# A change to a kernel

A Trainium2 kernel in raw Bass. Each change is traced through the code before it is run; then its result is given, and at the end why.

## The inputs

From the reference program:

~~~python
kernel_name = 'mk_prb_d1_jaxref_r8_8b841f'
~~~

The reference program's inputs, by name, type and shape:

~~~text
L0_attn_x: float32 [4, 1024, 128]
L0_attn_W_in: float32 [128, 128]
L0_attn_Kx: float32 [64, 1, 3]
L0_attn_Kz: float32 [64, 1, 3]
L0_attn_W_xproj: float32 [24, 64]
L0_attn_W_dt: float32 [64, 8]
L0_attn_b_dt: float32 [64]
L0_attn_A_log: float32 [64, 8]
L0_attn_D: float32 [64]
L0_attn_W_out: float32 [128, 128]
L0_ffn_w12: float32 [8, 512, 128]
L0_ffn_w3: float32 [8, 128, 256]
L0_ffn_gate_w: float32 [8, 128]
~~~

## The kernel

This version passes the check below. Parts that the changes do not touch are left out, as marked.

~~~python
from contextlib import ExitStack
import concourse.bass as bass
from concourse import mybir
ALU = mybir.AluOpType
ACT = mybir.ActivationFunctionType
AX_X = mybir.AxisListType.X
F32 = mybir.dt.float32
F32R = mybir.dt.float32r
P = 128
GROUP = 512
TILES = GROUP // P
LN_EPS = 1e-5
CLIP_MIN = 1e-4
A_MIN = 1e-4
PRE_MAX = 20.0
LOWEST = -3.0e38
GATE_STEPS = 16
RSTD_STEPS = 5
MARGIN_STEP = 8
class Stage:
    def __init__(self, sem, per, base=0):
        self.sem, self.per, self.base = sem, per, base
    def at(self, window, done):
        return window * self.per + (self.base + done)
def mixer_moe_kernel(nc, x, w_in_t, conv_taps, wx_bc_t, wx_dt, w_dt_t, b_dt, a_log, d_skip, w_out_y, w_out_yz,
                     w12_t, w3_t, gate_t, select, ident, rank_key, out):
    BATCHES, L, D = x.shape
    GROUPS = L // GROUP
    EXPERTS, H2 = w12_t.shape[1:]
    HB = H2 // 2 // P
    UNITS = EXPERTS
    HALVES = HB
    INNER = w_out_yz.shape[0] // 2
    NJ = a_log.shape[1]
    DTR = wx_dt.shape[0]
    DSTATE = wx_bc_t.shape[1] // 2
    assert D == P and 2 * INNER == P and GROUPS == 2 and HB == 2
    x_v = x.rearrange("b (g t p) d -> b g p t d", g=GROUPS, p=P)
    out_v = out.rearrange("b (g t p) d -> b g p t d", g=GROUPS, p=P)
    with ExitStack() as ctx:
        def sb(name, shape, dt=F32):
            return ctx.enter_context(nc.sbuf_tensor(name, shape, dt))
        def stage(name, per, base=0):
            return Stage(ctx.enter_context(nc.semaphore(name)), per, base)
        def event(name):
            return ctx.enter_context(nc.semaphore(name))
# ... lines 47 to 51 left out
        win_hi = sb("win_hi", [P, P], F32R)
        win_lo = sb("win_lo", [P, P], F32R)
# ... lines 54 to 79 left out
        x_sb = [sb(f"x_sb{s}", [P, TILES, D]) for s in range(2)]
        xt_hi = [sb(f"xt_hi{s}", [P, GROUP], F32R) for s in range(2)]
        xt_lo = [sb(f"xt_lo{s}", [P, GROUP], F32R) for s in range(2)]
        gates = [sb(f"gates{s}", [P, TILES, EXPERTS]) for s in range(2)]
        h_in = [sb(f"h_in{s}", [P, GROUP + 2]) for s in range(2)]
        acc = [sb(f"acc{s}", [P, TILES, D]) for s in range(2)]
        bn = sb("bn", [P, TILES, 6])
# ... lines 87 to 94 left out
        score = sb("score", [P, TILES, EXPERTS])
# ... lines 96 to 112 left out
        bc = sb("bc", [P, GROUP])
# ... lines 114 to 120 left out
        mix = sb("mix", [P, TILES, D])
        h_ps = [ctx.enter_context(nc.psum_tensor(f"h_ps{a}", [P, 2, GROUP], F32)) for a in range(2)]
        y_ps = [ctx.enter_context(nc.psum_tensor(f"y_ps{s}", [P, TILES, D], F32)) for s in range(2)]
        s_ps = [ctx.enter_context(nc.psum_tensor(f"s_ps{s}", [P, GROUP], F32)) for s in range(2)]
        small_loaded = event("small_loaded")
        late_loaded = event("late_loaded")
        w12_loaded = [event(f"w12_loaded{e}") for e in range(EXPERTS)]
        w3_loaded = event("w3_loaded")
        x_loaded = [event(f"x_loaded{s}") for s in range(2)]
        consts_set = event("consts_set")
        win_hi_done = event("win_hi_done")
        win_lo_done = event("win_lo_done")
# ... lines 133 to 137 left out
        w_comb_full = event("w_comb_full")
        wp_done = event("wp_done")
        w_out_done = event("w_out_done")
        bn_done = stage("bn_done", TILES, TILES)
        rstd_step = stage("rstd_step", RSTD_STEPS, RSTD_STEPS)
        xn_done = stage("xn_done", TILES, TILES)
        xt_full = stage("xt_full", 1, 1)
        xt_hi_done = stage("xt_hi_done", 1, 1)
        xt_lo_done = stage("xt_lo_done", 1, 1)
        score_full = stage("score_full", 1, 1)
        h_in_full = stage("h_in_full", 1, 1)
        h_in_done = stage("h_in_done", 1, 1)
        gate_stepped = stage("gate_stepped", GATE_STEPS, GATE_STEPS)
        lean_done = stage("lean_done", 1, 1)
        h_full = stage("h_full", UNITS * HALVES)
        silu_done = stage("silu_done", UNITS * HALVES)
        hid_done = stage("hid_done", UNITS * HALVES, 2)
        y_full = stage("y_full", UNITS, 2)
        gated_done = stage("gated_done", UNITS, 2)
        acc_done = stage("acc_done", UNITS + 1, 2)
# ... lines 158 to 161 left out
        bc_tanh_done = stage("bc_tanh_done", 1)
# ... lines 163 to 169 left out
        bx_done = stage("bx_done", NJ)
# ... lines 171 to 174 left out
        mix_full = stage("mix_full", 1)
        mix_done = stage("mix_done", 1, 1)
        block = ctx.enter_context(nc.Block())
        USES = ["xt", "score", "h_in", "proj"] + [f"bc{n}" for n in range(2 * NJ)] + ["mix"]
        def bank(g, use):
            return s_ps[(g * len(USES) + USES.index(use)) % 2]
        comb_ps = bank(-1, "proj")
        def flat(t):
            return t[:, :, :].rearrange("p t d -> p (t d)")
        SMALL = ((id_sb, ident), (win_f, w_in_t), (gate_f, gate_t), (key_sb, rank_key))
        LATE = ((sel_f, select), (taps, conv_taps), (wx_dt_sb, wx_dt), (w_dt_sb, w_dt_t), (b_dt_sb, b_dt),
                (a_in, a_log), (d_sb, d_skip), (wy_in, w_out_y), (wyz_in, w_out_yz), (wx_bc_sb, wx_bc_t))
        @block.sync
        def _(sp):
# ... lines 189 to 191 left out
            sp.dma_start(w12_f[:, 0, :], w12_t[:, 0, :]).then_inc(w12_loaded[0], 16)
            for dst, src in LATE:
                sp.dma_start(dst[:], src).then_inc(late_loaded, 16)
            for e in range(1, EXPERTS):
                sp.dma_start(w12_f[:, e, :], w12_t[:, e, :]).then_inc(w12_loaded[e], 16)
            sp.dma_start(x_sb[1][:, :, :], x_v[0, 1]).then_inc(x_loaded[1], 16)
            sp.dma_start(w3_sb[:, :, :, :], w3_t).then_inc(w3_loaded, 16)
            with sp.Fori(0, BATCHES) as i:
                for g in range(GROUPS):
                    w = i * GROUPS + g
                    sp.wait_ge(acc_done.sem, acc_done.at(w, 1))
                    sp.dma_start(x_sb[g][:, :, :], x_v[(i + 1) % BATCHES, g]).then_inc(x_loaded[g], 16)
                    sp.wait_ge(acc_done.sem, acc_done.at(w, UNITS + 1))
                    sp.dma_start(out_v[i, g], acc[g][:, :, :]).then_inc(out_stored[g], 16)
            for g in range(GROUPS):
                sp.wait_ge(out_stored[g], 16 * (BATCHES + 1))
                sp.wait_ge(x_loaded[g], 16 * (BATCHES + 1))
        @block.gpsimd
        def _(pool):
            for st in (hid_done, y_full, gated_done, acc_done, mix_done):
                pool.sem_inc(st.sem, st.base)
            for s in range(2):
                pool.sem_inc(out_stored[s], 16)
            nc.gpsimd.memset(wp[:, :], 0.0).then_inc(consts_set, 1)
            nc.gpsimd.memset(power[:, :], -0.5).then_inc(consts_set, 1)
            nc.gpsimd.memset(quarter[:, :], 0.25).then_inc(consts_set, 1)
            nc.gpsimd.memset(h_in[0][:, 0:1], 0.0).then_inc(consts_set, 1)
# ... lines 219 to 233 left out
                nc.gpsimd.tensor_tensor(var_eps[:, :], square_sum[:, :], gap_sq[:, :], ALU.add).then_inc(rstd_step.sem, 1)
                pool.wait_ge(rstd_step.sem, rstd_step.at(w, 4))
                nc.gpsimd.tensor_tensor(rstd[:, :], var_eps[:, :], power[:, :], ALU.pow).then_inc(rstd_step.sem, 1)
            inverse_deviation(-1)
            with pool.Fori(0, BATCHES) as i:
                for g in range(GROUPS):
                    w = i * GROUPS + g
# ... lines 241 to 248 left out
                    def sum_pair(p):
                        pool.wait_ge(c_state_done.sem, c_state_done.at(w, 2 * p + 2))
                        nc.gpsimd.tensor_tensor(bx[2 * p][:, :], bx[2 * p][:, :], bx[2 * p + 1][:, :],
                                                ALU.add).then_inc(state_sum_step.sem, 1)
                    inverse_deviation(w)
                    for u in range(UNITS):
                        add_expert(u)
                        if u == 5:
                            sum_pair(0)
                        if u == 6:
                            sum_pair(1)
                            pool.wait_ge(state_sum_step.sem, state_sum_step.at(w, 2))
                            nc.gpsimd.tensor_tensor(bx[0][:, :], bx[0][:, :], bx[2][:, :], ALU.add).then_inc(state_sum_step.sem, 1)
                    pool.wait_ge(mix_done.sem, mix_done.at(w, 1))
                    pool.wait_ge(acc_done.sem, acc_done.at(w, UNITS))
                    nc.gpsimd.tensor_tensor(flat(acc[g]), flat(acc[g]), flat(mix), ALU.add).then_inc(acc_done.sem, 1)
        @block.scalar
        def _(act):
            def keep_xt_hi(w, slot, ps):
                act.wait_ge(xt_full.sem, xt_full.at(w, 1))
                nc.scalar.copy(xt_hi[slot][:, :], ps[:, :]).then_inc(xt_hi_done.sem, 1)
            def keep_h_in(w, slot, ps, halo):
                act.wait_ge(h_in_full.sem, h_in_full.at(w, 1))
                last = nc.scalar.copy(h_in[slot][:, 1:GROUP + 1], ps[:, :])
# ... lines 273 to 276 left out
            def lean_to_best(w):
                act.wait_ge(gate_stepped.sem, gate_stepped.at(w, MARGIN_STEP + 1))
                nc.scalar.activation(lean[:, :], margin[:, :], ACT.Tanh, scale=0.5).then_inc(lean_done.sem, 1)
            keep_xt_hi(-1, 0, bank(-1, "xt"))
            act.wait_ge(small_loaded, 16 * len(SMALL))
            nc.scalar.copy(win_hi[:, :], win_f[:, :])
            nc.scalar.copy(gate_hi[:, :], gate_f[:, :]).then_inc(win_hi_done, 1)
            act.wait_ge(w12_loaded[0], 16)
            nc.scalar.copy(w12_hi[:, 0, :], w12_f[:, 0, :]).then_inc(w12_hi_done, 1)
            keep_h_in(-1, 0, bank(-1, "h_in"), False)
            act.wait_ge(late_loaded, 16 * len(LATE))
            nc.scalar.copy(sel_r[INNER:P, :, :], sel_f[INNER:P, :, :]).then_inc(sel_done, 1)
            act.wait_ge(consts_set, 1)
# ... lines 290 to 299 left out
            for e in range(1, EXPERTS):
                act.wait_ge(w12_loaded[e], 16)
                nc.scalar.copy(w12_hi[:, e, :], w12_f[:, e, :]).then_inc(w12_hi_done, 1)
            lean_to_best(-1)
            with act.Fori(0, BATCHES) as i:
                for g in range(GROUPS):
                    w = i * GROUPS + g
                    def silu(u, a):
                        act.wait_ge(h_full.sem, h_full.at(w, HALVES * u + a + 1))
                        nc.scalar.activation(g_sb[a][:, :], h_ps[a][:, 0, :], ACT.Silu).then_inc(silu_done.sem, 1)
# ... lines 310 to 314 left out
                    def bc_tanh():
                        act.wait_ge(proj_full.sem, proj_full.at(w, 1))
                        nc.scalar.activation(bc[INNER:P, :], bank(g, "proj")[INNER:P, :], ACT.Tanh).then_inc(bc_tanh_done.sem, 1)
# ... lines 318 to 326 left out
                            nc.scalar.activation(decay[j][:, :], delta[:, :], ACT.Exp, scale=a_neg[:, j:j + 1]).then_inc(decay_done.sem, 1)
                    for u in range(UNITS):
                        silu(u, 0)
                        if u == 1:
                            keep_xt_hi(w, 1 - g, bank(g, "xt"))
                        silu(u, 1)
                        if u == 1:
                            keep_h_in(w, 1 - g, bank(g, "h_in"), g == 0)
                        if u == 2:
                            conv_silu()
                        if u == 3:
                            bc_tanh()
                            nc.scalar.preload_act_table_set("natural_log_exp_and_others")
                            softplus()
                            decay_exp()
                            nc.scalar.preload_act_table_set("silu_and_others")
                        if u == 6:
                            lean_to_best(w)
        @block.vector
        def _(dve):
            def statistics(w, slot, loads):
                dve.wait_ge(x_loaded[slot], loads * 16)
                for t in range(TILES):
                    nc.vector.bn_stats(bn[:, t, :], x_sb[slot][:, t, :]).then_inc(bn_done.sem, 1)
            def normalise(w, slot):
                dve.wait_ge(rstd_step.sem, rstd_step.at(w, RSTD_STEPS))
                for t in range(TILES):
                    nc.vector.tensor_scalar(xn[:, t, :], x_sb[slot][:, t, :], mean[:, t:t + 1], rstd[:, t:t + 1],
                                            ALU.subtract, ALU.mult).then_inc(xn_done.sem, 1)
            def keep_xt_lo(w, slot, ps):
                dve.wait_ge(xt_hi_done.sem, xt_hi_done.at(w, 1))
                nc.vector.tensor_tensor(xt_lo[slot][:, :], ps[:, :], xt_hi[slot][:, :].bitcast(F32), ALU.subtract).then_inc(xt_lo_done.sem, 1)
            def wide(t):
                return t[:, :].unsqueeze(2).to_broadcast([P, TILES, EXPERTS])
            def gate_step(w, slot, ps, n):
# ... lines 362 to 390 left out
                elif n > 0 and m == 4:
                    last = nc.vector.tensor_tensor(one_hot[k][:, :, :], keyed[k][:, :, :], wide(key_max[k]), ALU.is_equal)
                last.then_inc(gate_stepped.sem, 1)
            statistics(-1, 0, 1)
            normalise(-1, 0)
            keep_xt_lo(-1, 0, bank(-1, "xt"))
            dve.wait_ge(win_hi_done, 1)
            nc.vector.tensor_tensor(win_lo[:, :], win_f[:, :], win_hi[:, :].bitcast(F32), ALU.subtract)
            nc.vector.tensor_tensor(gate_lo[:, :], gate_f[:, :], gate_hi[:, :].bitcast(F32), ALU.subtract).then_inc(win_lo_done, 1)
            dve.wait_ge(w12_hi_done, 1)
            nc.vector.tensor_tensor(w12_lo[:, 0, :], w12_f[:, 0, :], w12_hi[:, 0, :].bitcast(F32), ALU.subtract).then_inc(w12_lo_done, 1)
            gate_step(-1, 0, bank(-1, "score"), 0)
            dve.wait_ge(late_loaded, 16 * len(LATE))
            nc.vector.scalar_tensor_tensor(out=a_abs[:, :], in0=a_in[:, :], scalar=-1.0, in1=a_in[:, :],
                                           op0=ALU.mult, op1=ALU.max).then_inc(a_dve_step, 1)
# ... lines 406 to 413 left out
            for e in range(1, EXPERTS):
                dve.wait_ge(w12_hi_done, e + 1)
                nc.vector.tensor_tensor(w12_lo[:, e, :], w12_f[:, e, :], w12_hi[:, e, :].bitcast(F32), ALU.subtract).then_inc(w12_lo_done, 1)
                for n in range(2 * e - 1, 2 * e + 1):
                    gate_step(-1, 0, bank(-1, "score"), n)
            for n in range(2 * EXPERTS - 1, GATE_STEPS):
                gate_step(-1, 0, bank(-1, "score"), n)
            with dve.Fori(0, BATCHES) as i:
                for g in range(GROUPS):
                    w = i * GROUPS + g
                    def product(u, a):
                        dve.wait_ge(silu_done.sem, silu_done.at(w, HALVES * u + a + 1))
                        dve.wait_ge(y_full.sem, y_full.at(w, u - 1))
                        nc.vector.tensor_tensor(hid[u % 2][a][:, :], h_ps[a][:, 1, :], g_sb[a][:, :], ALU.mult).then_inc(hid_done.sem, 1)
                    def gate(u):
                        dve.wait_ge(y_full.sem, y_full.at(w, u + 1))
                        dve.wait_ge(acc_done.sem, acc_done.at(w, u - 1 if u > 1 else u - 2))
                        if u == 0:
                            dve.wait_ge(gate_stepped.sem, gate_stepped.at(w - 1, GATE_STEPS))
                        nc.vector.tensor_tensor(gated[u % 2][:, :, :], y_ps[u % 2][:, :, :],
                                                gates[g][:, :, u].unsqueeze(2).to_broadcast([P, TILES, D]), ALU.mult).then_inc(gated_done.sem, 1)
                    def convolve():
                        dve.wait_ge(h_in_done.sem, h_in_done.at(w, 1))
                        nc.vector.tensor_scalar(conv[:, :], h_in[g][:, 0:GROUP], taps[:, 0:1], None, ALU.mult).then_inc(conv_stepped.sem, 1)
                        for k in range(1, 3):
                            dve.wait_ge(conv_stepped.sem, conv_stepped.at(w, k))
                            nc.vector.scalar_tensor_tensor(out=conv[:, :], in0=h_in[g][:, k:k + GROUP], scalar=taps[:, k:k + 1],
                                                           in1=conv[:, :], op0=ALU.mult, op1=ALU.add).then_inc(conv_stepped.sem, 1)
                    def keep_pre():
                        dve.wait_ge(proj_full.sem, proj_full.at(w, 1))
                        nc.vector.tensor_scalar(pre[:, :], bank(g, "proj")[0:INNER, :], b_dt_sb[:, 0:1], PRE_MAX,
                                                ALU.add, ALU.min).then_inc(pre_done.sem, 1)
# ... lines 446 to 456 left out
                    def clip_delta():
                        dve.wait_ge(softplus_step.sem, softplus_step.at(w, 3))
                        nc.vector.tensor_scalar(delta[:, :], delta[:, :], CLIP_MIN, 1.0, ALU.max, ALU.min).then_inc(delta_done.sem, 1)
                    def clip_decay(j):
                        dve.wait_ge(decay_done.sem, decay_done.at(w, j + 1))
                        nc.vector.tensor_scalar(decay[j][:, :], decay[j][:, :], CLIP_MIN, 1.0, ALU.max, ALU.min).then_inc(clip_done.sem, 1)
# ... lines 463 to 467 left out
                    def scan(j):
                        dve.wait_ge(drive_done.sem, drive_done.at(w, j + 1))
                        first = 0.0 if g == 0 else state[0][j][:, GROUP - 1:GROUP]
                        nc.vector.tensor_tensor_scan(state[g][j][:, :], decay[j][:, :], bx[j][:, :], first, ALU.mult, ALU.add).then_inc(scan_done.sem, 1)
# ... lines 472 to 475 left out
                    def keep_mix():
                        dve.wait_ge(mix_full.sem, mix_full.at(w, 1))
                        nc.vector.tensor_copy(flat(mix), bank(g, "mix")[:, :]).then_inc(mix_done.sem, 1)
                    def next_gate(first, end):
                        for n in range(first, end):
                            gate_step(w, 1 - g, bank(g, "score"), n)
                    statistics(w, 1 - g, i + 1 + g)
                    for u in range(UNITS):
                        product(u, 0)
                        if u == 5:
                            negative_drive(0)
                            b_times_x(2)
                            scan(0)
                        if u == 6:
                            c_times_state(0)
                            scan(2)
                        if u == 7:
                            c_times_state(2)
                        product(u, 1)
                        if u > 0:
                            gate(u - 1)
                        if u == 0:
                            normalise(w, 1 - g)
                        if u == 1:
                            keep_xt_lo(w, 1 - g, bank(g, "xt"))
                            next_gate(0, 1)
                        if u == 2:
                            convolve()
                        if u == 3:
                            keep_pre()
                            next_gate(1, 4)
                            clip_delta()
                            split_bc()
                        if u == 4:
                            b_times_x(0)
                            clip_decay(0)
                            b_times_x(1)
                            clip_decay(1)
                            next_gate(4, 8)
                        if u == 5:
                            negative_drive(1)
                            b_times_x(3)
                            scan(1)
                            clip_decay(2)
                            clip_decay(3)
                            negative_drive(2)
                            next_gate(8, 12)
                        if u == 6:
                            c_times_state(1)
                            negative_drive(3)
                            scan(3)
                        if u == 7:
                            c_times_state(3)
                            next_gate(12, GATE_STEPS)
                            keep_mix()
                    gate(UNITS - 1)
        @block.tensor
        def _(pe):
            def transpose_xn(w, ps):
                pe.wait_ge(xn_done.sem, xn_done.at(w, TILES))
# ... lines 536 to 538 left out
            def three_pass(out_ps, left_hi, left_lo, right_hi, right_lo):
                nc.tensor.matmul(out_ps, left_lo, right_hi, start=True, stop=False)
                nc.tensor.matmul(out_ps, left_hi, right_lo, start=False, stop=False)
                return nc.tensor.matmul(out_ps, left_hi, right_hi, start=False, stop=True)
            def scores(w, slot, ps):
                pe.wait_ge(xt_lo_done.sem, xt_lo_done.at(w, 1))
                for t in range(TILES):
                    c = slice(t * P, (t + 1) * P)
                    last = three_pass(ps[:, t * EXPERTS:(t + 1) * EXPERTS], xt_hi[slot][:, c], xt_lo[slot][:, c],
                                      gate_hi[:, :], gate_lo[:, :])
                last.then_inc(score_full.sem, 1)
            def project_in(w, slot, ps):
                three_pass(ps[:, :], win_hi[:, :], win_lo[:, :], xt_hi[slot][:, :], xt_lo[slot][:, :]).then_inc(h_in_full.sem, 1)
            pe.wait_ge(small_loaded, 16 * len(SMALL))
            transpose_xn(-1, bank(-1, "xt"))
            pe.wait_ge(win_lo_done, 1)
            scores(-1, 0, bank(-1, "score"))
            project_in(-1, 0, bank(-1, "h_in"))
            pe.wait_ge(gate_stepped.sem, 1)
            pe.wait_ge(late_loaded, 16 * len(LATE))
            nc.tensor.matmul(comb_ps[0:INNER, 0:INNER], wx_dt_sb[:, :], w_dt_sb[:, :], start=True, stop=True).then_inc(w_comb_full, 1)
            pe.wait_ge(wp_done, 1)
            pe.wait_ge(h_in_done.sem, h_in_done.at(-1, 1))
            pe.wait_ge(sel_done, 1)
            pe.wait_ge(w_out_done, 3)
            with pe.Fori(0, BATCHES) as i:
                for g in range(GROUPS):
                    w = i * GROUPS + g
                    def hidden(u, a):
                        if g == 0 and a == 0:
                            pe.wait_ge(w12_lo_done, u + 1)
                        pe.wait_ge(hid_done.sem, hid_done.at(w, HALVES * u + a - 1))
                        for part in range(2):
                            c = slice((part * HALVES + a) * P, (part * HALVES + a + 1) * P)
                            last = three_pass(h_ps[a][:, part, :], w12_hi[:, u, c], w12_lo[:, u, c], xt_hi[g][:, :], xt_lo[g][:, :])
                        last.then_inc(h_full.sem, 1)
# ... lines 575 to 582 left out
                                                        start=(a == 0), stop=(a == HALVES - 1))
                        last.then_inc(y_full.sem, 1)
                    def project():
                        pe.wait_ge(xt_lo_done.sem, xt_lo_done.at(w, 1))
                        pe.wait_ge(gate_stepped.sem, gate_stepped.at(w, 1))
                        pe.wait_ge(xz_done.sem, xz_done.at(w, 1))
                        nc.tensor.matmul(bank(g, "proj")[:, :], wp[:, :], xz[0:INNER, :], start=True, stop=True).then_inc(proj_full.sem, 1)
                    def spread(n):
                        if n == 0:
                            pe.wait_ge(bc_split.sem, bc_split.at(w, 2))
                            pe.wait_ge(h_in_done.sem, h_in_done.at(w, 1))
                        elif n == 1:
                            pe.wait_ge(pre_done.sem, pre_done.at(w, 1))
                            pe.wait_ge(bc_tanh_done.sem, bc_tanh_done.at(w, 1))
                        elif n < NJ + 2:
                            pe.wait_ge(bx_done.sem, bx_done.at(w, n - 1))
                        else:
                            pe.wait_ge(c_state_done.sem, c_state_done.at(w, n - NJ - 1))
                        nc.tensor.matmul(bank(g, f"bc{n}")[:, :], sel_r[INNER:P, n, :], bc_r[INNER:P, :], start=True, stop=True).then_inc(bc_full.sem, 1)
                    def project_out():
# ... lines 603 to 605 left out
                            nc.tensor.matmul(bank(g, "mix")[:, c], bx[0][:, c], wy_neg[:, :], start=True, stop=False)
                            last = nc.tensor.matmul(bank(g, "mix")[:, c], xz[:, c], wxz[:, :], start=False, stop=True)
                        last.then_inc(mix_full.sem, 1)
                    for u in range(UNITS):
                        hidden(u, 0)
                        if u == 1:
                            transpose_xn(w, bank(g, "xt"))
                        if u == 5:
                            spread(2)
                        if u == 6:
                            spread(4)
                        if u == 7:
                            spread(6)
                        hidden(u, 1)
                        if u > 0:
                            expert_out(u - 1)
                        if u == 1:
                            pe.wait_ge(mix_done.sem, mix_done.at(w - 1, 1))
                            scores(w, 1 - g, bank(g, "score"))
                            project_in(w, 1 - g, bank(g, "h_in"))
                        if u == 3:
                            project()
                        if u == 4:
                            spread(0)
                            spread(1)
                        if u == 5:
                            spread(3)
                        if u == 6:
                            spread(5)
                        if u == 7:
                            spread(7)
                            project_out()
                    expert_out(UNITS - 1)
def kernel(**inputs):
# ... lines 640 to 650 left out
    experts, d, hidden = w3.shape
# ... lines 652 to 682 left out
    ins = {k: nc.dram_tensor(k, a.shape, mybir.dt.from_np(a.dtype), kind="ExternalInput").ap() for k, a in arrays.items()}
    out = nc.dram_tensor("out", arrays["x"].shape, F32, kind="ExternalOutput").ap()
# ... lines 685 to 688 left out
~~~

## The check

Each version is built for the chip and then run in the instruction-level simulator with its race detector on. The run must end, and the outputs must be finite and agree with the reference within bounds. A version can fail by a data race, a semaphore race, a deadlock, NaN or inf, wrong values, a read of memory that it has not written, or a refusal by the build. The simulator fills memory that was never written with NaN and refuses most reads of bytes that still belong to an earlier tile.

## Change 1, to the kernel above

~~~diff
--- before.py
+++ after.py
@@ -80,6 +80,8 @@
         x_sb = [sb(f"x_sb{s}", [P, TILES, D]) for s in range(2)]
         xt_hi = [sb(f"xt_hi{s}", [P, GROUP], F32R) for s in range(2)]
         xt_lo = [sb(f"xt_lo{s}", [P, GROUP], F32R) for s in range(2)]
+        new_hi = sb("new_hi", [P, GROUP], F32R)
+        new_lo = sb("new_lo", [P, GROUP], F32R)
         gates = [sb(f"gates{s}", [P, TILES, EXPERTS]) for s in range(2)]
         h_in = [sb(f"h_in{s}", [P, GROUP + 2]) for s in range(2)]
         acc = [sb(f"acc{s}", [P, TILES, D]) for s in range(2)]
@@ -126,6 +128,7 @@
         late_loaded = event("late_loaded")
         w12_loaded = [event(f"w12_loaded{e}") for e in range(EXPERTS)]
         w3_loaded = event("w3_loaded")
+        xt_moved = [event(f"xt_moved{s}") for s in range(2)]
         x_loaded = [event(f"x_loaded{s}") for s in range(2)]
         consts_set = event("consts_set")
         win_hi_done = event("win_hi_done")
@@ -138,18 +141,18 @@
         w_comb_full = event("w_comb_full")
         wp_done = event("wp_done")
         w_out_done = event("w_out_done")
-        bn_done = stage("bn_done", TILES, TILES)
-        rstd_step = stage("rstd_step", RSTD_STEPS, RSTD_STEPS)
-        xn_done = stage("xn_done", TILES, TILES)
-        xt_full = stage("xt_full", 1, 1)
-        xt_hi_done = stage("xt_hi_done", 1, 1)
-        xt_lo_done = stage("xt_lo_done", 1, 1)
-        score_full = stage("score_full", 1, 1)
-        h_in_full = stage("h_in_full", 1, 1)
-        h_in_done = stage("h_in_done", 1, 1)
-        gate_stepped = stage("gate_stepped", GATE_STEPS, GATE_STEPS)
-        lean_done = stage("lean_done", 1, 1)
-        h_full = stage("h_full", UNITS * HALVES)
+        bn_done = stage("bn_done", TILES, 2 * TILES)
+        rstd_step = stage("rstd_step", RSTD_STEPS, 2 * RSTD_STEPS)
+        xn_done = stage("xn_done", TILES, 2 * TILES)
+        xt_full = stage("xt_full", 1, 2)
+        xt_hi_done = stage("xt_hi_done", 1, 2)
+        xt_lo_done = stage("xt_lo_done", 1, 2)
+        score_full = stage("score_full", 1, 2)
+        h_in_full = stage("h_in_full", 1, 2)
+        h_in_done = stage("h_in_done", 1, 2)
+        gate_stepped = stage("gate_stepped", GATE_STEPS, 2 * GATE_STEPS)
+        lean_done = stage("lean_done", 1, 2)
+        h_full = stage("h_full", UNITS * HALVES, 2)
         silu_done = stage("silu_done", UNITS * HALVES)
         hid_done = stage("hid_done", UNITS * HALVES, 2)
         y_full = stage("y_full", UNITS, 2)
@@ -175,12 +178,16 @@
         mix_full = stage("mix_full", 1)
         mix_done = stage("mix_done", 1, 1)
         block = ctx.enter_context(nc.Block())
-        USES = ["xt", "score", "h_in", "proj"] + [f"bc{n}" for n in range(2 * NJ)] + ["mix"]
+        USES = (["proj"] + [f"bc{n}" for n in range(NJ)] + ["xt", "score", "h_in"]
+                + [f"bc{n}" for n in range(NJ, 2 * NJ)] + ["mix"])
+        FIRST_USES = ["xt-2", "score-2", "h_in-2", "xt-1", "score-1", "h_in-1"]
         def bank(g, use):
             return s_ps[(g * len(USES) + USES.index(use)) % 2]
-        comb_ps = bank(-1, "proj")
+        def first_bank(use):
+            return s_ps[FIRST_USES.index(use) % 2]
         def flat(t):
             return t[:, :, :].rearrange("p t d -> p (t d)")
+        comb_ps = flat(y_ps[1])
         SMALL = ((id_sb, ident), (win_f, w_in_t), (gate_f, gate_t), (key_sb, rank_key))
         LATE = ((sel_f, select), (taps, conv_taps), (wx_dt_sb, wx_dt), (w_dt_sb, w_dt_t), (b_dt_sb, b_dt),
                 (a_in, a_log), (d_sb, d_skip), (wy_in, w_out_y), (wyz_in, w_out_yz), (wx_bc_sb, wx_bc_t))
@@ -192,13 +199,17 @@
             sp.dma_start(w12_f[:, 0, :], w12_t[:, 0, :]).then_inc(w12_loaded[0], 16)
             for dst, src in LATE:
                 sp.dma_start(dst[:], src).then_inc(late_loaded, 16)
+            sp.dma_start(x_sb[1][:, :, :], x_v[0, 1]).then_inc(x_loaded[1], 16)
             for e in range(1, EXPERTS):
                 sp.dma_start(w12_f[:, e, :], w12_t[:, e, :]).then_inc(w12_loaded[e], 16)
-            sp.dma_start(x_sb[1][:, :, :], x_v[0, 1]).then_inc(x_loaded[1], 16)
             sp.dma_start(w3_sb[:, :, :, :], w3_t).then_inc(w3_loaded, 16)
             with sp.Fori(0, BATCHES) as i:
                 for g in range(GROUPS):
                     w = i * GROUPS + g
+                    sp.wait_ge(xt_lo_done.sem, xt_lo_done.at(w - 1, 1))
+                    sp.wait_ge(h_full.sem, h_full.at(w, 0))
+                    sp.dma_start(xt_hi[1 - g][:, :].bitcast(F32), new_hi[:, :].bitcast(F32)).then_inc(xt_moved[1 - g], 16)
+                    sp.dma_start(xt_lo[1 - g][:, :].bitcast(F32), new_lo[:, :].bitcast(F32)).then_inc(xt_moved[1 - g], 16)
                     sp.wait_ge(acc_done.sem, acc_done.at(w, 1))
                     sp.dma_start(x_sb[g][:, :, :], x_v[(i + 1) % BATCHES, g]).then_inc(x_loaded[g], 16)
                     sp.wait_ge(acc_done.sem, acc_done.at(w, UNITS + 1))
@@ -206,12 +217,14 @@
             for g in range(GROUPS):
                 sp.wait_ge(out_stored[g], 16 * (BATCHES + 1))
                 sp.wait_ge(x_loaded[g], 16 * (BATCHES + 1))
+            sp.wait_ge(xt_moved[0], 32 * (BATCHES + 1))
         @block.gpsimd
         def _(pool):
-            for st in (hid_done, y_full, gated_done, acc_done, mix_done):
+            for st in (h_full, hid_done, y_full, gated_done, acc_done, mix_done):
                 pool.sem_inc(st.sem, st.base)
             for s in range(2):
                 pool.sem_inc(out_stored[s], 16)
+            pool.sem_inc(xt_moved[0], 32)
             nc.gpsimd.memset(wp[:, :], 0.0).then_inc(consts_set, 1)
             nc.gpsimd.memset(power[:, :], -0.5).then_inc(consts_set, 1)
             nc.gpsimd.memset(quarter[:, :], 0.25).then_inc(consts_set, 1)
@@ -234,6 +247,7 @@
                 nc.gpsimd.tensor_tensor(var_eps[:, :], square_sum[:, :], gap_sq[:, :], ALU.add).then_inc(rstd_step.sem, 1)
                 pool.wait_ge(rstd_step.sem, rstd_step.at(w, 4))
                 nc.gpsimd.tensor_tensor(rstd[:, :], var_eps[:, :], power[:, :], ALU.pow).then_inc(rstd_step.sem, 1)
+            inverse_deviation(-2)
             inverse_deviation(-1)
             with pool.Fori(0, BATCHES) as i:
                 for g in range(GROUPS):
@@ -250,23 +264,23 @@
                         pool.wait_ge(c_state_done.sem, c_state_done.at(w, 2 * p + 2))
                         nc.gpsimd.tensor_tensor(bx[2 * p][:, :], bx[2 * p][:, :], bx[2 * p + 1][:, :],
                                                 ALU.add).then_inc(state_sum_step.sem, 1)
-                    inverse_deviation(w)
                     for u in range(UNITS):
-                        add_expert(u)
-                        if u == 5:
+                        if u == 3:
+                            inverse_deviation(w)
+                        if u == 6:
                             sum_pair(0)
-                        if u == 6:
                             sum_pair(1)
                             pool.wait_ge(state_sum_step.sem, state_sum_step.at(w, 2))
                             nc.gpsimd.tensor_tensor(bx[0][:, :], bx[0][:, :], bx[2][:, :], ALU.add).then_inc(state_sum_step.sem, 1)
+                        add_expert(u)
                     pool.wait_ge(mix_done.sem, mix_done.at(w, 1))
                     pool.wait_ge(acc_done.sem, acc_done.at(w, UNITS))
                     nc.gpsimd.tensor_tensor(flat(acc[g]), flat(acc[g]), flat(mix), ALU.add).then_inc(acc_done.sem, 1)
         @block.scalar
         def _(act):
-            def keep_xt_hi(w, slot, ps):
+            def keep_xt_hi(w, hi, ps):
                 act.wait_ge(xt_full.sem, xt_full.at(w, 1))
-                nc.scalar.copy(xt_hi[slot][:, :], ps[:, :]).then_inc(xt_hi_done.sem, 1)
+                nc.scalar.copy(hi[:, :], ps[:, :]).then_inc(xt_hi_done.sem, 1)
             def keep_h_in(w, slot, ps, halo):
                 act.wait_ge(h_in_full.sem, h_in_full.at(w, 1))
                 last = nc.scalar.copy(h_in[slot][:, 1:GROUP + 1], ps[:, :])
@@ -277,13 +291,15 @@
             def lean_to_best(w):
                 act.wait_ge(gate_stepped.sem, gate_stepped.at(w, MARGIN_STEP + 1))
                 nc.scalar.activation(lean[:, :], margin[:, :], ACT.Tanh, scale=0.5).then_inc(lean_done.sem, 1)
-            keep_xt_hi(-1, 0, bank(-1, "xt"))
+            keep_xt_hi(-2, xt_hi[0], first_bank("xt-2"))
             act.wait_ge(small_loaded, 16 * len(SMALL))
             nc.scalar.copy(win_hi[:, :], win_f[:, :])
             nc.scalar.copy(gate_hi[:, :], gate_f[:, :]).then_inc(win_hi_done, 1)
             act.wait_ge(w12_loaded[0], 16)
             nc.scalar.copy(w12_hi[:, 0, :], w12_f[:, 0, :]).then_inc(w12_hi_done, 1)
-            keep_h_in(-1, 0, bank(-1, "h_in"), False)
+            keep_h_in(-2, 0, first_bank("h_in-2"), False)
+            keep_xt_hi(-1, new_hi, first_bank("xt-1"))
+            keep_h_in(-1, 1, first_bank("h_in-1"), True)
             act.wait_ge(late_loaded, 16 * len(LATE))
             nc.scalar.copy(sel_r[INNER:P, :, :], sel_f[INNER:P, :, :]).then_inc(sel_done, 1)
             act.wait_ge(consts_set, 1)
@@ -300,6 +316,7 @@
             for e in range(1, EXPERTS):
                 act.wait_ge(w12_loaded[e], 16)
                 nc.scalar.copy(w12_hi[:, e, :], w12_f[:, e, :]).then_inc(w12_hi_done, 1)
+            lean_to_best(-2)
             lean_to_best(-1)
             with act.Fori(0, BATCHES) as i:
                 for g in range(GROUPS):
@@ -327,20 +344,22 @@
                             nc.scalar.activation(decay[j][:, :], delta[:, :], ACT.Exp, scale=a_neg[:, j:j + 1]).then_inc(decay_done.sem, 1)
                     for u in range(UNITS):
                         silu(u, 0)
-                        if u == 1:
-                            keep_xt_hi(w, 1 - g, bank(g, "xt"))
+                        if u == 0:
+                            conv_silu()
                         silu(u, 1)
                         if u == 1:
-                            keep_h_in(w, 1 - g, bank(g, "h_in"), g == 0)
+                            bc_tanh()
                         if u == 2:
-                            conv_silu()
-                        if u == 3:
-                            bc_tanh()
                             nc.scalar.preload_act_table_set("natural_log_exp_and_others")
                             softplus()
                             decay_exp()
                             nc.scalar.preload_act_table_set("silu_and_others")
-                        if u == 6:
+                        if u == 4:
+                            act.wait_ge(xt_moved[1 - g], 32 * (i + 1 + g))
+                            keep_xt_hi(w, new_hi, bank(g, "xt"))
+                        if u == 5:
+                            keep_h_in(w, g, bank(g, "h_in"), g == 1)
+                        if u == 7:
                             lean_to_best(w)
         @block.vector
         def _(dve):
@@ -353,9 +372,9 @@
                 for t in range(TILES):
                     nc.vector.tensor_scalar(xn[:, t, :], x_sb[slot][:, t, :], mean[:, t:t + 1], rstd[:, t:t + 1],
                                             ALU.subtract, ALU.mult).then_inc(xn_done.sem, 1)
-            def keep_xt_lo(w, slot, ps):
+            def keep_xt_lo(w, hi, lo, ps):
                 dve.wait_ge(xt_hi_done.sem, xt_hi_done.at(w, 1))
-                nc.vector.tensor_tensor(xt_lo[slot][:, :], ps[:, :], xt_hi[slot][:, :].bitcast(F32), ALU.subtract).then_inc(xt_lo_done.sem, 1)
+                nc.vector.tensor_tensor(lo[:, :], ps[:, :], hi[:, :].bitcast(F32), ALU.subtract).then_inc(xt_lo_done.sem, 1)
             def wide(t):
                 return t[:, :].unsqueeze(2).to_broadcast([P, TILES, EXPERTS])
             def gate_step(w, slot, ps, n):
@@ -391,15 +410,18 @@
                 elif n > 0 and m == 4:
                     last = nc.vector.tensor_tensor(one_hot[k][:, :, :], keyed[k][:, :, :], wide(key_max[k]), ALU.is_equal)
                 last.then_inc(gate_stepped.sem, 1)
-            statistics(-1, 0, 1)
-            normalise(-1, 0)
-            keep_xt_lo(-1, 0, bank(-1, "xt"))
+            statistics(-2, 0, 1)
+            normalise(-2, 0)
+            keep_xt_lo(-2, xt_hi[0], xt_lo[0], first_bank("xt-2"))
             dve.wait_ge(win_hi_done, 1)
             nc.vector.tensor_tensor(win_lo[:, :], win_f[:, :], win_hi[:, :].bitcast(F32), ALU.subtract)
             nc.vector.tensor_tensor(gate_lo[:, :], gate_f[:, :], gate_hi[:, :].bitcast(F32), ALU.subtract).then_inc(win_lo_done, 1)
             dve.wait_ge(w12_hi_done, 1)
             nc.vector.tensor_tensor(w12_lo[:, 0, :], w12_f[:, 0, :], w12_hi[:, 0, :].bitcast(F32), ALU.subtract).then_inc(w12_lo_done, 1)
-            gate_step(-1, 0, bank(-1, "score"), 0)
+            statistics(-1, 1, 1)
+            normalise(-1, 1)
+            gate_step(-2, 0, first_bank("score-2"), 0)
+            keep_xt_lo(-1, new_hi, new_lo, first_bank("xt-1"))
             dve.wait_ge(late_loaded, 16 * len(LATE))
             nc.vector.scalar_tensor_tensor(out=a_abs[:, :], in0=a_in[:, :], scalar=-1.0, in1=a_in[:, :],
                                            op0=ALU.mult, op1=ALU.max).then_inc(a_dve_step, 1)
@@ -415,9 +437,10 @@
                 dve.wait_ge(w12_hi_done, e + 1)
                 nc.vector.tensor_tensor(w12_lo[:, e, :], w12_f[:, e, :], w12_hi[:, e, :].bitcast(F32), ALU.subtract).then_inc(w12_lo_done, 1)
                 for n in range(2 * e - 1, 2 * e + 1):
-                    gate_step(-1, 0, bank(-1, "score"), n)
-            for n in range(2 * EXPERTS - 1, GATE_STEPS):
-                gate_step(-1, 0, bank(-1, "score"), n)
+                    gate_step(-2, 0, None, n)
+            gate_step(-2, 0, None, 15)
+            for n in range(GATE_STEPS):
+                gate_step(-1, 1, first_bank("score-1"), n)
             with dve.Fori(0, BATCHES) as i:
                 for g in range(GROUPS):
                     w = i * GROUPS + g
@@ -429,11 +452,11 @@
                         dve.wait_ge(y_full.sem, y_full.at(w, u + 1))
                         dve.wait_ge(acc_done.sem, acc_done.at(w, u - 1 if u > 1 else u - 2))
                         if u == 0:
-                            dve.wait_ge(gate_stepped.sem, gate_stepped.at(w - 1, GATE_STEPS))
+                            dve.wait_ge(gate_stepped.sem, gate_stepped.at(w - 2, GATE_STEPS))
                         nc.vector.tensor_tensor(gated[u % 2][:, :, :], y_ps[u % 2][:, :, :],
                                                 gates[g][:, :, u].unsqueeze(2).to_broadcast([P, TILES, D]), ALU.mult).then_inc(gated_done.sem, 1)
                     def convolve():
-                        dve.wait_ge(h_in_done.sem, h_in_done.at(w, 1))
+                        dve.wait_ge(h_in_done.sem, h_in_done.at(w - 1, 1))
                         nc.vector.tensor_scalar(conv[:, :], h_in[g][:, 0:GROUP], taps[:, 0:1], None, ALU.mult).then_inc(conv_stepped.sem, 1)
                         for k in range(1, 3):
                             dve.wait_ge(conv_stepped.sem, conv_stepped.at(w, k))
@@ -476,59 +499,53 @@
                     def keep_mix():
                         dve.wait_ge(mix_full.sem, mix_full.at(w, 1))
                         nc.vector.tensor_copy(flat(mix), bank(g, "mix")[:, :]).then_inc(mix_done.sem, 1)
-                    def next_gate(first, end):
+                    def new_gate(first, end):
                         for n in range(first, end):
-                            gate_step(w, 1 - g, bank(g, "score"), n)
-                    statistics(w, 1 - g, i + 1 + g)
+                            gate_step(w, g, bank(g, "score"), n)
+                    convolve()
                     for u in range(UNITS):
                         product(u, 0)
-                        if u == 5:
-                            negative_drive(0)
+                        if u == 3:
                             b_times_x(2)
-                            scan(0)
-                        if u == 6:
-                            c_times_state(0)
-                            scan(2)
-                        if u == 7:
-                            c_times_state(2)
+                            b_times_x(3)
                         product(u, 1)
                         if u > 0:
                             gate(u - 1)
-                        if u == 0:
-                            normalise(w, 1 - g)
                         if u == 1:
-                            keep_xt_lo(w, 1 - g, bank(g, "xt"))
-                            next_gate(0, 1)
+                            keep_pre()
+                            split_bc()
                         if u == 2:
-                            convolve()
+                            clip_delta()
+                            b_times_x(0)
+                            b_times_x(1)
+                            statistics(w, g, i + 2)
                         if u == 3:
-                            keep_pre()
-                            next_gate(1, 4)
-                            clip_delta()
-                            split_bc()
+                            for j in range(NJ):
+                                clip_decay(j)
+                            normalise(w, g)
                         if u == 4:
-                            b_times_x(0)
-                            clip_decay(0)
-                            b_times_x(1)
-                            clip_decay(1)
-                            next_gate(4, 8)
+                            negative_drive(0)
+                            negative_drive(1)
+                            keep_xt_lo(w, new_hi, new_lo, bank(g, "xt"))
+                            scan(0)
                         if u == 5:
-                            negative_drive(1)
-                            b_times_x(3)
                             scan(1)
-                            clip_decay(2)
-                            clip_decay(3)
                             negative_drive(2)
-                            next_gate(8, 12)
+                            negative_drive(3)
+                            new_gate(0, 1)
+                            scan(2)
+                            scan(3)
+                            c_times_state(0)
                         if u == 6:
                             c_times_state(1)
-                            negative_drive(3)
-                            scan(3)
+                            c_times_state(2)
+                            c_times_state(3)
+                            new_gate(1, 8)
                         if u == 7:
-                            c_times_state(3)
-                            next_gate(12, GATE_STEPS)
+                            new_gate(8, 14)
                             keep_mix()
                     gate(UNITS - 1)
+                    new_gate(14, GATE_STEPS)
         @block.tensor
         def _(pe):
             def transpose_xn(w, ps):
@@ -540,25 +557,30 @@
                 nc.tensor.matmul(out_ps, left_lo, right_hi, start=True, stop=False)
                 nc.tensor.matmul(out_ps, left_hi, right_lo, start=False, stop=False)
                 return nc.tensor.matmul(out_ps, left_hi, right_hi, start=False, stop=True)
-            def scores(w, slot, ps):
+            def scores(w, hi, lo, ps):
                 pe.wait_ge(xt_lo_done.sem, xt_lo_done.at(w, 1))
                 for t in range(TILES):
                     c = slice(t * P, (t + 1) * P)
-                    last = three_pass(ps[:, t * EXPERTS:(t + 1) * EXPERTS], xt_hi[slot][:, c], xt_lo[slot][:, c],
+                    last = three_pass(ps[:, t * EXPERTS:(t + 1) * EXPERTS], hi[:, c], lo[:, c],
                                       gate_hi[:, :], gate_lo[:, :])
                 last.then_inc(score_full.sem, 1)
-            def project_in(w, slot, ps):
-                three_pass(ps[:, :], win_hi[:, :], win_lo[:, :], xt_hi[slot][:, :], xt_lo[slot][:, :]).then_inc(h_in_full.sem, 1)
+            def project_in(w, hi, lo, ps):
+                three_pass(ps[:, :], win_hi[:, :], win_lo[:, :], hi[:, :], lo[:, :]).then_inc(h_in_full.sem, 1)
             pe.wait_ge(small_loaded, 16 * len(SMALL))
-            transpose_xn(-1, bank(-1, "xt"))
+            transpose_xn(-2, first_bank("xt-2"))
             pe.wait_ge(win_lo_done, 1)
-            scores(-1, 0, bank(-1, "score"))
-            project_in(-1, 0, bank(-1, "h_in"))
-            pe.wait_ge(gate_stepped.sem, 1)
+            scores(-2, xt_hi[0], xt_lo[0], first_bank("score-2"))
+            project_in(-2, xt_hi[0], xt_lo[0], first_bank("h_in-2"))
+            pe.wait_ge(gate_stepped.sem, gate_stepped.at(-2, 1))
+            transpose_xn(-1, first_bank("xt-1"))
+            pe.wait_ge(h_in_done.sem, h_in_done.at(-2, 1))
+            scores(-1, new_hi, new_lo, first_bank("score-1"))
+            project_in(-1, new_hi, new_lo, first_bank("h_in-1"))
             pe.wait_ge(late_loaded, 16 * len(LATE))
             nc.tensor.matmul(comb_ps[0:INNER, 0:INNER], wx_dt_sb[:, :], w_dt_sb[:, :], start=True, stop=True).then_inc(w_comb_full, 1)
             pe.wait_ge(wp_done, 1)
             pe.wait_ge(h_in_done.sem, h_in_done.at(-1, 1))
+            pe.wait_ge(gate_stepped.sem, gate_stepped.at(-1, 1))
             pe.wait_ge(sel_done, 1)
             pe.wait_ge(w_out_done, 3)
             with pe.Fori(0, BATCHES) as i:
@@ -567,6 +589,8 @@
                     def hidden(u, a):
                         if g == 0 and a == 0:
                             pe.wait_ge(w12_lo_done, u + 1)
+                        if u == 0 and a == 0:
+                            pe.wait_ge(xt_moved[g], 32 * i + 32)
                         pe.wait_ge(hid_done.sem, hid_done.at(w, HALVES * u + a - 1))
                         for part in range(2):
                             c = slice((part * HALVES + a) * P, (part * HALVES + a + 1) * P)
@@ -583,19 +607,20 @@
                                                         start=(a == 0), stop=(a == HALVES - 1))
                         last.then_inc(y_full.sem, 1)
                     def project():
-                        pe.wait_ge(xt_lo_done.sem, xt_lo_done.at(w, 1))
-                        pe.wait_ge(gate_stepped.sem, gate_stepped.at(w, 1))
                         pe.wait_ge(xz_done.sem, xz_done.at(w, 1))
                         nc.tensor.matmul(bank(g, "proj")[:, :], wp[:, :], xz[0:INNER, :], start=True, stop=True).then_inc(proj_full.sem, 1)
                     def spread(n):
                         if n == 0:
                             pe.wait_ge(bc_split.sem, bc_split.at(w, 2))
-                            pe.wait_ge(h_in_done.sem, h_in_done.at(w, 1))
+                            pe.wait_ge(mix_done.sem, mix_done.at(w - 1, 1))
                         elif n == 1:
                             pe.wait_ge(pre_done.sem, pre_done.at(w, 1))
-                            pe.wait_ge(bc_tanh_done.sem, bc_tanh_done.at(w, 1))
-                        elif n < NJ + 2:
+                        elif n < NJ:
                             pe.wait_ge(bx_done.sem, bx_done.at(w, n - 1))
+                        elif n == NJ:
+                            pe.wait_ge(gate_stepped.sem, gate_stepped.at(w, 1))
+                        elif n == NJ + 1:
+                            pe.wait_ge(h_in_done.sem, h_in_done.at(w, 1))
                         else:
                             pe.wait_ge(c_state_done.sem, c_state_done.at(w, n - NJ - 1))
                         nc.tensor.matmul(bank(g, f"bc{n}")[:, :], sel_r[INNER:P, n, :], bc_r[INNER:P, :], start=True, stop=True).then_inc(bc_full.sem, 1)
@@ -607,33 +632,34 @@
                             last = nc.tensor.matmul(bank(g, "mix")[:, c], xz[:, c], wxz[:, :], start=False, stop=True)
                         last.then_inc(mix_full.sem, 1)
                     for u in range(UNITS):
+                        if u == 4:
+                            pe.wait_ge(bx_done.sem, bx_done.at(w, NJ - 1))
+                            transpose_xn(w, bank(g, "xt"))
+                        if u == 5:
+                            pe.wait_ge(bx_done.sem, bx_done.at(w, NJ))
+                            scores(w, new_hi, new_lo, bank(g, "score"))
+                            project_in(w, new_hi, new_lo, bank(g, "h_in"))
                         hidden(u, 0)
                         if u == 1:
-                            transpose_xn(w, bank(g, "xt"))
-                        if u == 5:
+                            project()
+                        if u == 2:
                             spread(2)
                         if u == 6:
-                            spread(4)
-                        if u == 7:
-                            spread(6)
+                            spread(NJ + 2)
                         hidden(u, 1)
+                        if u == 2:
+                            spread(3)
+                        if u == 6:
+                            spread(NJ + 3)
                         if u > 0:
                             expert_out(u - 1)
                         if u == 1:
-                            pe.wait_ge(mix_done.sem, mix_done.at(w - 1, 1))
-                            scores(w, 1 - g, bank(g, "score"))
-                            project_in(w, 1 - g, bank(g, "h_in"))
-                        if u == 3:
-                            project()
-                        if u == 4:
                             spread(0)
                             spread(1)
                         if u == 5:
-                            spread(3)
-                        if u == 6:
-                            spread(5)
+                            spread(NJ)
+                            spread(NJ + 1)
                         if u == 7:
-                            spread(7)
                             project_out()
                     expert_out(UNITS - 1)
 def kernel(**inputs):
~~~

### Trace

1. Hunks in order.
 - Buffers and semaphores: `new_hi` and `new_lo` (F32R, 512 columns each) and the two `xt_moved` semaphores are added. Bases of eleven front stages double, and `h_full` gets base 2.
 - `USES` is reordered, `FIRST_USES` is added, and `comb_ps` moves to `y_ps[1]`.
 - sync: `x_sb[1]` loads earlier. Per window, two DMAs copy `new_hi`/`new_lo` into `xt_hi[1 - g]`/`xt_lo[1 - g]`.
 - gpsimd: start increments for `h_full` and `xt_moved[0]`. `inverse_deviation` moves to u=3, and the pair sums move.
 - scalar: prologue for windows -2 and -1; the loop work is rescheduled.
 - vector: the same prologue; the loop work is rescheduled.
 - tensor: prologue, the waits of `spread`, and the positions of `project`, `spread`, `transpose_xn` and `scores`.

2. Window arithmetic. Window -2 puts group 0 straight into `xt_hi[0]`; window -1 puts group 1 into `new_hi`. With base 2, `h_in_done.at(-1, 1)` is -1+2+1 = 2 and `gate_stepped.at(-2, 1)` is -32+32+1 = 1. Both counts are reached by the two prologue passes.

3. Can `h_full.at(0, 0)` = 2 be met by the wrong increments? gpsimd adds 2 to `h_full` first and 32 to `xt_moved[0]` later on the same queue. The first `hidden(0, 0)` has `pe.wait_ge(xt_moved[g], 32 * i + 32)`, so tensor increments come after the gpsimd one. That ordering holds.

4. Does the move overwrite `xt_hi[1 - g]` under a reader? The DMA waits for `h_full.at(w, 0)` = 16w+2, which means all 16 `hidden` calls of window w-1 have completed. Counts: at w=0, slot 1 rises to 32, and window 1 waits for `xt_moved[1] >= 32`. At w=1, slot 0 rises from 32 to 64, and window 2 (i=1) waits for 64. At the end slot 0 stands at 32*(BATCHES+1), which is what sync waits for. Each wait asks for the full total of both DMAs, as the Trainium skill's DMA page requires (only the full count means that the data landed).

5. Who may overwrite `new_hi`? `keep_xt_hi(w, new_hi, ...)` waits for `xt_moved[1 - g] >= 32 * (i + 1 + g)`, so that window's copy is finished. scalar's earlier `keep_h_in(w-1)` waited for `h_in_full`, after `scores` and `project_in` had read it. `new_lo` is written after `xt_hi_done`, hence after both. No unordered access is found there. Both sides of the DMA are bitcast to F32, so no cast is asked of the sync queue.

6. Prologue banks. `first_bank` gives xt-2:0, score-2:1, h_in-2:0, xt-1:1, score-1:0, h_in-1:1. `transpose_xn(-1)` follows the wait for `gate_stepped.at(-2, 1)`, `scores(-1)` follows the wait for `h_in_done.at(-2, 1)`, and `project_in(-1)` follows `xt_lo_done` of -1. The vector queue reaches `normalise(-1, 1)` before `gate_step(-2, 0)`, so the tensor wait for `xn_done` is fed. scalar reaches `keep_xt_hi(-1)` before `keep_h_in(-1)`, in the order in which tensor produces them. For window -2, `gate_step` receives `None` for n > 0; its body is partly left out and is not guessed at.

7. Loop banks. NJ is 4, because `spread` runs 0 to 7, so `USES` has 13 names: proj, bc0-3, xt, score, h_in, bc4-7, mix. Each use needs the readers of the use two places back. bc2 waits for `bx_done` 1 and bc3 for 2; xt waits for 3, score for 4. bc4 waits for `gate_stepped`, bc5 for `h_in_done`, and bc6 and bc7 for `c_state_done` 1 and 2. bc0 waits for the previous `mix_done`. For bc1 the wait for `bc_tanh_done` was dropped; `bc_split` probably implies it, but `split_bc` is partly left out. The bank rotation thus gives no printed fault, so what remains is whether queue positions satisfy these waits.

8. Window 0, u = 0 and 1. vector runs `convolve()` before the loop, scalar runs `conv_silu()` after `silu(0, 0)`, and tensor calls `project()` between `hidden(1, 0)` and `hidden(1, 1)`. Then tensor issues `expert_out(0)`, `spread(0)`, `spread(1)`. vector does `product(1, 0)`, `product(1, 1)`, `gate(0)`, `keep_pre()`, `split_bc()`. `gate(0)` needs `expert_out(0)`, which tensor issues before it waits for `bc_split`. scalar reaches `bc_tanh` after `silu(1, 1)`, whose `hidden(1, 1)` needs no later vector work. This unit can proceed.

9. Window 0, u = 2 on tensor. The order is `hidden(2, 0)`, `spread(2)`, `hidden(2, 1)`, `spread(3)`, `expert_out(1)`. `hidden(2, 0)` waits for `hid_done.at(0, 3)`, three products, which u = 0 and 1 supply. `spread(2)` takes the branch `elif n < NJ` and executes `pe.wait_ge(bx_done.sem, bx_done.at(w, n - 1))`. `bx_done` has per 4 and base 0, so the value is 1: one `b_times_x` must have completed. Does the vector queue reach one?

10. vector at u = 2 runs `product(2, 0)`, `product(2, 1)`, `gate(1)`, `clip_delta()`, then `b_times_x(0)`. The only calls before `product(u, 1)` are `b_times_x(2)` and `b_times_x(3)`, under `if u == 3`. `product(2, 1)` waits for `silu_done.at(0, 2*2 + 1 + 1)` = 6. The sixth `silu` is `silu(2, 1)`, waiting for `h_full.at(0, 6)` = 0+2+6 = 8. gpsimd contributes 2 and five finished `hidden` calls contribute 5, making 7. The missing increment is `last.then_inc(h_full.sem, 1)` of `hidden(2, 1)`.

11. `hidden(2, 1)` stands behind `spread(2)` on the tensor queue. The cycle is `spread(2)` → `b_times_x(0)` → `product(2, 1)` → `silu(2, 1)` → `hidden(2, 1)` → `spread(2)`. Could a tensor matmul pass the blocked one? The Trainium skill's TensorE page states that matmuls start and complete in program order and only weight loads are pulled ahead, so it cannot.

12. Could something else raise `bx_done`? It is not in the gpsimd start list, its base is 0, and the passing version's `spread(2)` at u=5 followed `b_times_x(0)` at u=4. The body of `b_times_x` is partly left out, but four calls per window match `per` = NJ, and no printed line increments it elsewhere.

13. A second cycle runs through the same wait. `gate(1)`, also ahead of `b_times_x(0)`, waits for `y_full.at(0, 2)` = 4; the start gives 2 and `expert_out(0)` gives 1. `expert_out(1)` lies behind both `spread(2)` and `spread(3)` on tensor. Moving only `product` would therefore not release it.

14. Remaining places, briefly. `spread(6)` at u=6 needs `c_times_state(0)`, which vector issues at u=5, and `spread(7)` follows `hidden(6, 1)`. The u=4 wait for `bx_done` 3 is fed by vector at u=3. `conv_silu` rewrites its output after `silu(0, 0)`, whose `h_full` follows the previous `project_out` on the tensor queue. No other cycle or race appears in the printed lines.

15. Weighing. The buffer hand-over and bank rotation trace cleanly, while the u=2 cycle holds on every schedule and is met in the first window. A refusal over the F32 DMA into F32R buffers is a lesser possibility. The forecast is that tensor, scalar and vector stop at u=2 of window 0 and the run ends in deadlock.

Verdict before the run: it deadlocks (chance of passing: 4 in 100).

### Result

The version deadlocked.

~~~text
DeadlockException: Deadlock detected!
simulate(): machine quiescent with 10 timeline(s) still parked — deadlock:
  Core 0: PE waits for DVE, DVE waits for ACT, ACT waits for PE.
  The program has branches, so an instruction said to be still to come may never run.
  Core 0: PE is stuck at I-1633 (Matmult, kernel.py:626): bx_done (Sem156) is 0 and must be >= 1. DVE I-920 (TensorTensor, kernel.py:479) would add 1, but comes 8 instructions after I-905, where DVE is stuck; 7 more instructions would add to it.
  Core 0: DVE is stuck at I-905 (EventSemaphore, just before kernel.py:450): silu_done (Sem138) is 5 and must be >= 6. ACT I-487 (Activation, kernel.py:326) adds 1 on each pass of its loop, and ACT is stuck in that loop at I-519; 31 more instructions would add to it.
  Core 0: ACT is stuck at I-519 (Activation, kernel.py:326): h_full (Sem137) is 7 and must be >= 8. PE I-1557 (Matmult, kernel.py:559) adds 1 on each pass of its loop, and PE is stuck in that loop at I-1633; 31 more instructions would add to it.
  Core 0: SP is stuck at I-2228 (FusedRegOps, just before kernel.py:216): acc_done (Sem142) is 3 and must be
~~~

## Trying a fix

Steps 9 to 13 found it: PE lacks `bx_done` 1, DVE `silu_done` 6, ACT `h_full` 8. The repair moves `spread(2)` and `spread(3)` to u=3. `spread(NJ + 3)` repeats the slip: it awaits `c_times_state(1)` behind `gate(5)`, yet precedes `expert_out(5)`; it must follow it.

~~~diff
--- before.py
+++ after.py
@@ -643,13 +643,11 @@
                         if u == 1:
                             project()
-                        if u == 2:
+                        if u == 3:
                             spread(2)
                         if u == 6:
                             spread(NJ + 2)
                         hidden(u, 1)
-                        if u == 2:
+                        if u == 3:
                             spread(3)
-                        if u == 6:
-                            spread(NJ + 3)
                         if u > 0:
                             expert_out(u - 1)
@@ -660,4 +658,6 @@
                             spread(NJ)
                             spread(NJ + 1)
+                        if u == 6:
+                            spread(NJ + 3)
                         if u == 7:
                             project_out()
~~~

At u=2 tensor now issues `hidden(2, 1)` and `expert_out(1)` freely, so vector reaches `b_times_x(0)` and `b_times_x(1)`. At u=3 `hidden(3, 1)` needs only six products, so `spread(3)` feeds `b_times_x(3)`. At u=6 `expert_out(5)` releases `gate(5)` before `spread(7)` waits. The spread order and bank order stay unchanged. Left-out bodies, the F32 moves and races in later windows remain the risk; a pass is likelier than not. Chance of passing: 77 in 100.

The patched version passed the check.

The run confirms that the patched version passes the check; it was not run on a chip. The patch cures the order and adds no wait. It gives up the change's placing of `spread(2)` and `spread(3)` beside unit 2's matmuls. No run tested the move of `spread(NJ + 3)` alone. That `c_times_state(1)` supplies its count is a guess at left-out lines, though a likely one.

## Why change 1 failed

The rule comes from the Trainium skill: matmuls start and complete in program order, and the Vector queue is strict FIFO. A matmul's wait must therefore never need work that stands behind that matmul. Before the change, `spread(2)` at u=5 followed the `b_times_x(0)` of u=4, and `spread(7)` at u=7 followed `expert_out(6)`. A chip would hang too, because no further increment can arrive.

The trace in hindsight. The forecast was right, and steps 9 to 11 decided it. Step 13's `gate(1)` cycle is real in the code but is not the one reported; the patched version lacks it, since `expert_out(1)` no longer stands behind either spread.

Step 14 is false: "No other cycle or race appears in the printed lines." `spread(NJ + 3)` waits for `c_state_done` 7-4-1 = 2, likely given by `c_times_state(1)`, which follows `gate(5)`. That gate needs `y_full` 8, so `expert_out(5)`, which stood behind `spread(NJ + 3)`. No run reached this cycle; in the patched version `expert_out(5)` comes first.

Step 12's count for the unseen `b_times_x` is settled: the message names one add plus 7 more, 8 in all, which is four calls in each of the two unrolled windows. Step 7's `split_bc` doubt cannot be closed from the printed lines, but the patched version also leaves the `bc_tanh_done` wait out of `spread(1)` and passed the race detector.

To carry over. When matmuls with waits are moved among others on one in-order queue, find for each wait its producer's place on the other queue, and check that neither that producer nor anything ahead of it needs, directly or through a further queue, work behind the waiting matmul; repeat it for every moved wait, also after a first cycle is found.
